# A change to a kernel

A Trainium2 kernel in raw Bass. Each change is traced through the code before it is run; then its result is given, and at the end why.

## The inputs

From the reference program:

~~~python
kernel_name = 'mk_metaformer_d2_conv_nchw768_r4_e2e7c2'
~~~

The reference program's inputs, by name, type and shape:

~~~text
x: float32 [16, 192, 16, 16]
L0_conv_Wg: float32 [16, 192, 192]
L0_conv_bg: float32 [16, 192]
L0_ffn_gate_w: float32 [192, 8]
L0_ffn_w_up: float32 [8, 192, 768]
L0_ffn_b_up: float32 [8, 768]
L0_ffn_w_down: float32 [8, 768, 192]
L0_ffn_b_down: float32 [8, 192]
L1_conv_Wq: float32 [192, 192]
L1_conv_Wk: float32 [192, 192]
L1_conv_Wv: float32 [192, 192]
L1_conv_Wb: float32 [192, 12]
L1_conv_Wo: float32 [192, 192]
L1_ffn_Wg: float32 [192, 8]
L1_ffn_W1: float32 [8, 192, 768]
L1_ffn_b1: float32 [8, 768]
L1_ffn_W2: float32 [8, 768, 192]
L1_ffn_b2: float32 [8, 192]
~~~

## The kernel

This version passes the check below. Parts that the changes do not touch are left out, as marked.

~~~python
from contextlib import ExitStack
import concourse.bass as bass
from concourse import mybir
F32 = mybir.dt.float32
F32R = mybir.dt.float32r
I32 = mybir.dt.int32
U32 = mybir.dt.uint32
ALU = mybir.AluOpType
ACT = mybir.ActivationFunctionType
AX_X = mybir.AxisListType.X
P = 128
def spread(ap, axis, n):
    wide = ap.unsqueeze(axis)
    shape = list(wide.shape)
    shape[axis] = n
    return wide.broadcast_to(shape)
def repeat(eng, trips, body):
    body(0)
    if trips > 1:
        with eng.Fori(1, trips) as i:
            body(i)
def repeat_to_last(eng, trips, body):
    body(0, True, trips == 1)
    if trips > 2:
        with eng.Fori(1, trips - 1) as i:
            body(i, False, False)
    if trips > 1:
        body(trips - 1, False, True)
def one(t, i):
    return t[:, bass.ds(i, 1), :].rearrange("p o c -> p (o c)")
def later(i):
    return not isinstance(i, int)
class Order:
    def __init__(self, eng, sem):
        self.eng, self.sem, self.base, self.k, self.it, self.per = eng, sem, 0, 0, 0, 0
    def mark(self, ins):
        ins.then_inc(self.sem, 1)
        self.k += 1
        return ins
    def wait(self):
        self.eng.wait_ge(self.sem, self.it * self.per + (self.base + self.k))
    def trip(self, i, per):
        self.it, self.per, self.k = i, per, 0
    def end_trip(self):
        assert self.k == self.per, f"the body leaves {self.k} marks"
    def leave(self, trips):
        self.base, self.k, self.it, self.per = self.base + self.per * trips, 0, 0, 0
def metaformer(nc, x, conv_w, conv_b, moe_args, delta_args, out, stages=9):
    B, C, H, W = x.shape
    L = H * W
    T = B * L
    NT = T // P
    CK = C // 2
    NG = conv_w.shape[0]
    GS = 4
    E = moe_args[0][0].shape[1]
    FF = moe_args[0][1].shape[2]
    FK = FF // P
    FH = FF // 2
    SLOT_TILES = 2 * NT + E - 1
    assert SLOT_TILES % 2 == 1
    REGION = T + P
    AHEAD = 2
    LISTED = SLOT_TILES + AHEAD
    with ExitStack() as top:
# ... lines 66 to 78 left out
        before = sb("before", [P, P])
# ... lines 80 to 91 left out
        with ExitStack() as c, nc.Block() as block:
            iota_i = sb("iota_i", [P, P], I32, c)
            @block.gpsimd
            def _(pool):
# ... lines 96 to 108 left out
                for dst, n, step, mult in ((expert_no, E, 1, 0), (tile_no, LISTED, 1, 0), (lane_no, 1, 0, 1)):
                    order.mark(pool.iota(iota_i[:, 0:n], pattern=[[step, n]], base=0, channel_multiplier=mult))
# ... lines 111 to 124 left out
        def group_stats(v, order, i):
# ... lines 126 to 133 left out
            order.mark(v.tensor_copy(mu_var[:, bass.ds(i * GS, GS), :], aggr[:]))
# ... lines 135 to 146 left out
        def moe(n, act_fn, w1, w2, b2, w_sem, w_full, ctx, load, next_eps):
# ... lines 148 to 157 left out
            Q = 4
            RING = 4
            with ExitStack() as rc:
                xn = sb(nm("xn"), [P, RING, Q, C], ctx=rc)
# ... lines 162 to 190 left out
                scattered = [sem(nm(f"scattered{u}_")) for u in range(RING)]
                TRIPS = NT // (RING * Q)
                with nc.Block() as block:
                    @block.sync
                    def _(sp):
                        sp.dma_start(gate[:], gate_w.rearrange("(k c) e -> c k e", k=2)).then_inc(gate_in, 16)
                    @block.tensor
                    def _(pe):
                        pe.wait_ge(gate_in, 16 * (n + 1))
                        def score(g, u):
                            pe.wait_ge(xn_ready, g * Q + Q)
                            for q in range(Q):
                                for k in range(2):
                                    last = pe.transpose(psT[:, k, q, :], xn[:, u, q, k * CK:(k + 1) * CK], ident[:])
# ... lines 205 to 211 left out
                        def body(i, first, last):
                            for u in range(RING):
                                pe.wait_ge(carry_ready, i * RING + (u + 1))
                                pe.matmul(psR[:, 0:Q * E], before[:], taken[:].rearrange("p q e -> p (q e)"),
                                          start=True, stop=False)
                                pe.matmul(psR[:, 0:Q * E], ones[:], carry[:, 0:Q, :].rearrange("p q e -> p (q e)"),
                                          start=False, stop=True).then_inc(rank_psum, 1)
                                if first and u == 0:
                                    score(1, 1)
                                if not (last and u >= RING - 2):
                                    score(i * RING + (u + 2), (u + 2) % RING)
# ... lines 223 to 227 left out
                    def _(act):
                        if load:
                            load(act)
                        def body(i):
                            for u in range(RING):
                                act.wait_ge(xnT_psum, i * RING + (u + 1))
                                act.activation(xnT[:], psT[:], ACT.Copy).then_inc(xnT_ready, 1)
                        repeat(act, TRIPS, body)
                        act.wait_ge(exp_in, n + 1)
                        act.activation(ex[:], ex[:], ACT.Exp).then_inc(exp_done, 1)
                    @block.gpsimd
                    def _(pool):
                        def body(i):
                            for u in range(RING):
                                pool.wait_ge(row_ready, i * RING + (u + 1))
                                pool.nop(nofuse=True)
                                for q in range(Q):
                                    for k in range(2):
                                        pool.indirect_dma_start(
                                            expert_rows, bass.IndirectOffsetOnAxis(row[:, u, q, k:k + 1], 0),
                                            xn[:, u, q, :], None).then_inc(scattered[u], 16)
                        repeat(pool, TRIPS, body)
                        pool.wait_ge(pad_ready, n + 1)
                        for e in range(E):
                            pool.indirect_dma_start(expert_rows, bass.IndirectOffsetOnAxis(pad[:, e:e + 1], 0),
# ... lines 253 to 257 left out
                    def _(v):
# ... lines 259 to 262 left out
                        def normalise(i, u, first):
# ... lines 264 to 266 left out
                            for q in range(Q):
                                tile = i * (RING * Q) + (u * Q + q)
                                at = bass.ds(tile, 1)
                                v.tensor_scalar(xn[:, at_ring, q, :], one(res, tile), mu_var[:, at, 0], rstd[:, at],
                                                ALU.subtract, ALU.mult).then_inc(xn_ready, 1)
                        def body(i, first, last):
                            order.trip(i, RING * (3 * Q + 11))
                            for u in range(RING):
# ... lines 275 to 277 left out
                                group = bass.ds(g * Q, Q)
# ... lines 279 to 292 left out
                                order.mark(v.tensor_tensor(
                                    chosen.rearrange("p q k e -> p (q k) e"), spread(expert_no[:], 1, 2 * Q),
                                    spread(idf[:].rearrange("p q k -> p (q k)"), 2, E), ALU.is_equal))
# ... lines 296 to 308 left out
                                order.mark(v.tensor_tensor(mine[:], spread(place[:], 2, 2), chosen, ALU.mult))
# ... lines 310 to 312 left out
                                order.mark(v.scalar_tensor_tensor(rowf[:], idf[:], float(REGION), rank[:, group, :],
                                                                  ALU.mult, ALU.add))
# ... lines 315 to 328 left out
                        step(v.scalar_tensor_tensor(padf[:], expert_no[:], float(REGION), total[:], ALU.mult, ALU.add))
# ... lines 330 to 335 left out
                        step(v.tensor_tensor_scan(upto[:], ones[:, 0:E], tiles[:], 0.0, ALU.mult, ALU.add))
                        step(v.tensor_tensor(base[:], upto[:], tiles[:], ALU.subtract))
                        step(v.tensor_scalar(base[:], base[:], float(P), None, ALU.mult))
                        step(v.tensor_tensor(wide[:], pick[:].rearrange("p t k e -> p (t k) e"), spread(base[:], 1, 2 * NT), ALU.mult))
# ... lines 340 to 342 left out
                        step(v.tensor_tensor(past[:], spread(tile_no[:], 2, E), spread(upto[:], 1, LISTED), ALU.is_ge))
                        step(v.tensor_reduce(lf[:, 0, :], past[:], AX_X, ALU.add))
                        step(v.tensor_tensor(skipped[:], past[:], spread(tiles[:], 1, LISTED), ALU.mult))
                        step(v.tensor_reduce(lf[:, 1, :], skipped[:], AX_X, ALU.add))
                        step(v.tensor_tensor(lf[:, 1, :], tile_no[:], lf[:, 1, :], ALU.subtract))
                        step(v.tensor_scalar(lf[:, 2, :], lf[:, 0, :], float(REGION // P), None, ALU.mult))
                        step(v.tensor_tensor(lf[:, 1, :], lf[:, 1, :], lf[:, 2, :], ALU.add))
                        step(v.tensor_scalar(lf[:, 3, :], lf[:, 0, :], float(E), None, ALU.is_lt))
                        step(v.tensor_tensor(lf[:, 0, :], lf[:, 0, :], lf[:, 3, :], ALU.mult))
                        step(v.tensor_tensor(lf[:, 1, :], lf[:, 1, :], lf[:, 3, :], ALU.mult))
# ... lines 353 to 356 left out
                        step(v.tensor_tensor(wide[:].rearrange("p (t k) e -> p t k e", k=2), pick[:], spread(ex[:], 2, 2), ALU.mult))
                        step(v.tensor_reduce(prob[:].rearrange("p t k -> p (t k)"), wide[:], AX_X, ALU.add))
                        step(v.tensor_tensor(prob[:], prob[:], spread(den[:], 2, 2), ALU.mult))
                        dve_leaves(order)
            with ExitStack() as tc:
# ... lines 362 to 375 left out
                x_in = [sem(nm(f"x_in{u}_")) for u in range(2)]
                y_out = [sem(nm(f"y_out{u}_")) for u in range(2)]
# ... lines 378 to 381 left out
                def split_weights(eng, e):
                    for k in range(2):
                        n_k = CK + 1 - k
                        eng.tensor_copy(w1_hi[0:n_k, k, e, :], w1[0:n_k, k, e, :]).then_inc(split, 1)
                        eng.wait_ge(split, 4 * e + 2 * k + 1)
                        eng.tensor_tensor(w1[0:n_k, k, e, :].bitcast(F32R), w1[0:n_k, k, e, :],
                                          w1_hi[0:n_k, k, e, :].bitcast(F32), ALU.subtract).then_inc(split, 1)
                with nc.Block() as block:
                    @block.sync
                    def _(sp):
                        def load(tile, u):
                            r = sp.value_load(listed[0:1, 1, bass.ds(tile, 1)], min_val=0, max_val=E * REGION // P - 1)
                            sp.dma_start(xt[:, u, :], rows_of_tiles[bass.ds(r, 1), :, :].rearrange("t p c -> (t p) c")).then_inc(x_in[u], 16)
                        for u in range(2):
                            load(u, u)
                        def store(tile, u):
                            sp.wait_ge(y_ready, tile + 1)
                            sp.nop(nofuse=True)
                            sp.dma_start(out_tiles[bass.ds(tile, 1), :, :].rearrange("t p c -> (t p) c"), y[:, u, :]).then_inc(y_out[u], 16)
                        def body(i):
                            for u in range(2):
                                sp.wait_ge(xT_psum, i * 2 + (u + 1))
                                load(i * 2 + (u + 2), u)
                                if later(i) or u:
                                    store(i * 2 + (u - 1), 1 - u)
                        repeat(sp, TRIPS, body)
                        store(LAST - 1, 1)
                        store(LAST, 0)
                        for u in range(2):
                            sp.wait_ge(x_in[u], 16 * (TRIPS + 1))
                            sp.wait_ge(y_out[u], 16 * (TRIPS + 1 - u))
                    @block.tensor
                    def _(pe):
                        pe.wait_ge(w_sem, w_full)
                        pe.wait_ge(ones_set, 1)
                        def turn_x(tile, u, trip):
                            pe.wait_ge(x_in[u], trip * 16 + 16)
# ... lines 419 to 421 left out
                        def expert(tile):
                            return pe.value_load(listed[0:1, 0, bass.ds(tile, 1)], min_val=0, max_val=E - 1)
                        def up(tile, u, e, first=False):
# ... lines 425 to 428 left out
                            for f in range(2):
                                cols = slice(f * FH, (f + 1) * FH)
                                for k in range(2):
                                    n_k = CK + 1 - k
                                    pe.matmul(psU[:, f, 0:FH], xT_hi[0:n_k, u, k, :], w1_hi[0:n_k, k, bass.ds(e, 1), cols],
                                              start=k == 0, stop=False)
                                    pe.matmul(psU[:, f, 0:FH], xT_hi[0:n_k, u, k, :], w1[0:n_k, k, bass.ds(e, 1), cols].bitcast(F32R),
                                              start=False, stop=False)
                                    last = pe.matmul(psU[:, f, 0:FH], xT_lo[0:CK, u, k, :], w1_hi[0:CK, k, bass.ds(e, 1), cols],
# ... lines 438 to 451 left out
                        def down(tile, u, e, first=False):
# ... lines 453 to 455 left out
                            for k in range(FK):
                                last = pe.matmul(psY[:, 0:C], hT[:, u, k, :], w2[:, k, bass.ds(e, 1), :],
                                                 start=k == 0, stop=k == FK - 1)
                            last.then_inc(y_psum, 1)
                        def body(i):
                            for u in range(2):
                                tile = i * 2 + u
                                e_next, e = expert(tile + 1), expert(tile)
                                turn_hidden(tile, u, first=not later(i) and not u)
                                pe.wait_ge(x_lo_ready, tile + 2)
                                turn_x(tile + 2, u, i + 1)
                                up(tile + 1, 1 - u, e_next)
                                down(tile, u, e, first=not later(i) and not u)
                        repeat(pe, TRIPS, body)
# ... lines 470 to 473 left out
                    def _(act):
# ... lines 475 to 483 left out
                        def body(i):
                            for u in range(2):
                                act.wait_ge(up_psum, i * 2 + (u + 1))
                                turn(i * 2 + (u + 2), u)
                                hidden(i * 2 + (u + 1), 1 - u)
                        repeat(act, TRIPS, body)
                    @block.vector
                    def _(v):
                        v.tensor_copy(xT_hi[CK:CK + 1, :, 0, :], spread(ones[CK:CK + 1, :], 1, 2)).then_inc(ones_set, 1)
# ... lines 493 to 503 left out
                        def add_bias(tile, u, stored):
                            e = v.value_load(listed[0:1, 0, bass.ds(tile, 1)], min_val=0, max_val=E - 1)
# ... lines 506 to 508 left out
                            v.tensor_tensor(y[:, u, :], psY[:, 0:C], b2[:, bass.ds(e, 1), :].rearrange("p o c -> p (o c)"), ALU.add).then_inc(y_ready, 1)
                        def body(i):
                            for u in range(2):
                                tile = i * 2 + u
                                copy_hidden(tile, u)
                                x_rest(tile + 2, u)
                                add_bias(tile, u, i if later(i) else None)
                        repeat(v, TRIPS, body)
# ... lines 517 to 519 left out
                    def _(pool):
                        pool.wait_ge(split, 4)
                        for e in range(1, E):
                            split_weights(pool, e)
            with ExitStack() as gc:
                got = sb(nm("got"), [P, 4, 2, C], ctx=gc)
                at_idx = sb(nm("at_idx"), [P, 4, 2], U32, ctx=gc)
                gathered = [sem(nm(f"gathered{u}_")) for u in range(4)]
# ... lines 528 to 534 left out
                with nc.Block() as block:
                    @block.gpsimd
                    def _(pool):
                        def body(i):
                            for u in range(4):
                                pool.wait_ge(idx_set, i * 4 + (u + 1))
                                pool.nop(nofuse=True)
                                for k in range(2):
                                    pool.indirect_dma_start(got[:, u, k, :], None, slot_out,
                                                            bass.IndirectOffsetOnAxis(at_idx[:, u, k:k + 1], 0)).then_inc(gathered[u], 16)
                        repeat(pool, TRIPS, body)
                    @block.vector
                    def _(v):
# ... lines 548 to 550 left out
                        def body(i, first, last):
                            order.trip(i, GS + (STATS_MARKS if next_eps else 0))
                            for u in range(4):
                                at = bass.ds(i * 4 + u, 1)
                                v.wait_ge(gathered[u], i * 32 + 32)
                                order.mark(v.scalar_tensor_tensor(one(res, i * 4 + u), got[:, u, 0, :], prob[:, at, 0], one(res, i * 4 + u),
                                                                  ALU.mult, ALU.add))
                                order.wait()
                                v.scalar_tensor_tensor(one(res, i * 4 + u), got[:, u, 1, :], prob[:, at, 1], one(res, i * 4 + u),
                                                       ALU.mult, ALU.add).then_inc(added, 1)
# ... lines 561 to 574 left out
                    if next_eps:
                        @block.scalar
                        def _(act):
                            deviations_act(act, next_eps)
                    else:
                        @block.tensor
                        def _(pe):
                            for b in range(B):
                                pe.wait_ge(added, 2 * b + 2)
                                if b >= 2:
                                    pe.wait_ge(o_copied, b - 1)
                                for k in range(2):
                                    for s in range(2):
                                        last = pe.transpose(ps_o[:, b % 2, k, s * P:(s + 1) * P],
                                                            res[:, 2 * b + s, k * CK:(k + 1) * CK], ident[:])
                                last.then_inc(o_turned, 1)
                        @block.scalar
                        def _(act):
                            def body(i):
                                for b in range(2):
                                    act.wait_ge(o_turned, i * 2 + (b + 1))
                                    if later(i):
                                        act.wait_ge(o_out[b], i * 32)
                                    act.activation(oc[:, b, :, :], ps_o[:, b, :, :], ACT.Copy).then_inc(o_copied, 1)
                            repeat(act, TRIPS, body)
                        @block.sync
                        def _(sp):
                            def body(i):
                                for b in range(2):
                                    sp.wait_ge(o_copied, i * 2 + (b + 1))
                                    sp.nop(nofuse=True)
                                    for k in range(2):
                                        sp.dma_start(out[bass.ds(i * 2 + b, 1), k * CK:(k + 1) * CK, :, :].rearrange("b c h w -> (b c) (h w)"),
                                                     oc[:, b, k, :]).then_inc(o_out[b], 16)
                            repeat(sp, TRIPS, body)
                            for b in range(2):
                                sp.wait_ge(o_out[b], 32 * TRIPS)
        def delta(ctx):
# ... lines 613 to 640 left out
            at = 0
            def cut(n):
                nonlocal at
                at += n
                return area3[:, at - n:at]
# ... lines 646 to 649 left out
            assert at <= AREA3
# ... lines 651 to 669 left out
            kk_out = [sem(f"kk_out{u}_") for u in range(2)]
# ... lines 671 to 677 left out
            def expand_keys(eng, hb, k, c, ready):
# ... lines 679 to 681 left out
                eng.tensor_tensor(k_blk[:, n % 4, :, :].rearrange("c p (h t) -> c p h t", h=HC),
                                  spread(wqT[:, k, 8 * c:8 * c + 8, 0:K], 2, HC), spread(blocks[:], 1, 8),
                                  ALU.mult).then_inc(ready, 1)
            SOLVE_HEADS, OUT_HEADS = 3, 4
            POOL_PRODUCTS = K - 1 + K
            def solve_product(eng, f, i, lo, hi):
                return eng.tensor_tensor(tmp[:, lo * X * i:hi * X * i].rearrange("p (h x j) -> p h x j", h=hi - lo, x=X),
                                         spread(kp[:, f, i, lo:hi, 0:i], 2, X),
                                         z[:, 0:i, f * C + lo * X:f * C + hi * X].rearrange("p j (h x) -> p h x j", x=X), ALU.mult)
            def out_product(eng, f, m, i, lo, hi):
                n_j = 2 * m + 2
                at = i * CK * n_j
                return eng.tensor_tensor(tmp[:, at + lo * D * n_j:at + hi * D * n_j].rearrange("p (h e j) -> p h e j", h=hi - lo, e=D),
                                         spread(kp[:, f, K + 2 * m + i, lo:hi, 0:n_j], 2, D),
                                         uo_sys[:, f, 0:n_j, lo * D:hi * D].rearrange("p j (h e) -> p h e j", h=hi - lo), ALU.mult)
            with nc.Block() as block:
                @block.gpsimd
                def _(pool):
# ... lines 700 to 708 left out
                    with pool.Fori(0, HALVES) as hb:
# ... lines 710 to 721 left out
                        pool.tensor_tensor(kp[:, 1, 0:K, :, :], kp[:, 1, 0:K, :, :], spread(beta[:, :, HC:NH], 3, K), ALU.mult).then_inc(S["masked"], 1)
# ... lines 723 to 741 left out
                def _(sp):
# ... lines 743 to 745 left out
                    for hf in range(HALVES * 2):
                        for j in range(4):
                            for b in range(2):
                                sp.dma_start(yk_rows[hf, :, X * j + K:X * j + X, b * C:(b + 1) * C],
                                             spread(zeros[0:NCH, :], 1, K)).then_inc(S["z_rows"], 16)
                    sp.wait_ge(S["z_rows"], 16 * HALVES * 2 * 4 * 2)
                    with sp.Fori(0, HALVES) as hb:
                        def key_rows(f, b, j, part):
                            lo = (2 * b + part) * CK
                            return yk_rows[bass.ds(hb * 2 + f, 1), :, X * j:X * j + K, lo:lo + CK].rearrange("o n x c -> (o n) x c")
# ... lines 756 to 762 left out
                        for f in range(2):
                            sc = hb * 2 + f
                            for c in range(NC // 2):
# ... lines 766 to 768 left out
                                sp.dma_start(kq_rows[bass.ds(hb * 2 + f, 1), 4 * c:4 * c + 4, :, :].rearrange("o g p c -> (o p) g c"),
# ... lines 770 to 776 left out
                            chunk_rows = kq_rows[bass.ds(hb * 2 + f, 1), :, :, :].rearrange("o g (j x) c -> (o g j) x c", j=4)
# ... lines 778 to 780 left out
                        for f in range(2):
# ... lines 782 to 791 left out
                            def load(n, u):
                                sp.dma_start(yk[:, u, :, :].rearrange("p b m -> p (b m)"),
                                             yk_rows[bass.ds(hb * 2 + f, 1), bass.ds(n, 1), :, :].rearrange("o n p m -> (o n p) m")).then_inc(yk_in[u], 16)
                            for u in range(2):
                                load(u, u)
                            def chunks(i, more):
                                for u in range(2):
                                    sp.wait_ge(S["uo_ready"], sc * (2 * NCH) + (i * 4 + (2 * u + 2)))
                                    sp.nop(nofuse=True)
                                    sp.dma_start(uo_rows[bass.ds(hb * 2 + f, 1), bass.ds(i * 2 + u, 1), :, :, :].rearrange("o n b p m -> (o n p) b m"),
# ... lines 802 to 813 left out
                            for b in range(2):
                                for j in range(4):
                                    p0 = (b * 4 + j) * NCH
                                    sp.dma_start(uo_sys[p0:p0 + NCH, f, :, :].rearrange("p x c -> p (x c)"),
                                                 uo_rows[bass.ds(hb * 2 + f, 1), :, b, X * j:X * j + X, :].rearrange("o n x c -> (o n) (x c)")).then_inc(S["uo_in"], 16)
                @block.tensor
                def _(pe):
# ... lines 821 to 917 left out
                def _(act):
                    with act.Fori(0, HALVES) as hb:
# ... lines 920 to 946 left out
                        for f in range(2):
# ... lines 948 to 960 left out
                            with act.Fori(0, NCH // 2) as i:
                                for u in range(2):
                                    act.wait_ge(S["wq_free"], sc * (NCH + 2) + (i * 2 + (u + 1)))
                                    act.activation(wq_n[:, u, :, :], wqT[:, f, :, :].rearrange("c (b n) x -> c b n x", n=NCH)[:, :, bass.ds(i * 2 + u, 1), :].rearrange("c b o x -> c b (o x)"),
# ... lines 965 to 970 left out
                def _(v):
                    order = dve_order(v)
                    v.nop().then_inc(S["half_open"], 1)
                    with v.Fori(0, HALVES) as hb:
# ... lines 975 to 979 left out
                        for g in range(4):
# ... lines 981 to 984 left out
                            for q in range(4):
                                tile = hb * HT + (4 * g + q)
                                v.tensor_scalar(tn[:, u, q, :], one(res, tile), mu_var[:, bass.ds(tile, 1), 0], rstd[:, bass.ds(tile, 1)],
                                                ALU.subtract, ALU.mult).then_inc(S["t_ready"], 1)
                            v.wait_ge(S["t_ready"], hb * 16 + (4 * g + 4))
                            four = res[:, bass.ds(hb * HT + 4 * g, 4), :]
# ... lines 991 to 993 left out
                        for g in range(8):
                            sq = tmp[:, 0:4 * C].rearrange("p (t c) -> p t c", t=2)
                            v.wait_ge(S["proj_act"], hb * (2 * K) + 4 * (g + 1))
                            step(v.tensor_tensor(sq, qkv[:, 2 * g:2 * g + 2, 0:2 * C], qkv[:, 2 * g:2 * g + 2, 0:2 * C], ALU.mult))
# ... lines 998 to 1001 left out
                        for g in range(4):
                            four = heads(qkv[:, 4 * g:4 * g + 4, 0:2 * C])
                            v.tensor_tensor(four, four, spread(ss[:, 4 * g:4 * g + 4, :], 3, D), ALU.mult).then_inc(S["norms"], 1)
                        v.wait_ge(S["gates"], hb + 1)
                        v.wait_ge(S["norms"], hb * 5 + 5)
                        order.mark(v.tensor_tensor(zv[:, :, :, :, 0], heads(qkv[:, :, 2 * C:3 * C]), spread(beta[:], 3, D), ALU.mult))
                        order.mark(v.tensor_tensor(zv[:, :, :, :, 1], heads(qkv[:, :, C:2 * C]), spread(beta[:], 3, D), ALU.mult))
# ... lines 1009 to 1016 left out
                        step(v.tensor_tensor(kp[:, 0, 0:K, :, :], kp[:, 0, 0:K, :, :], spread(beta[:, :, 0:HC], 3, K), ALU.mult))
# ... lines 1018 to 1054 left out
                        def scan(f, beside_update, between_states, beside_products):
# ... lines 1056 to 1059 left out
                            for n in range(NCH):
# ... lines 1061 to 1064 left out
                                for s in range(2):
                                    at = slice(64 * s, 64 * s + 64)
                                    v.wait_ge(S["ws_psum"], sc * (2 * NCH) + (2 * n + s + 1))
                                    v.tensor_tensor(uo[at, u, :, :], yk[at, u, :, 0:CK],
                                                    bank[at, 4 + s, 0:C].rearrange("x (b c) -> x b c", b=2), ALU.subtract).then_inc(S["uo_ready"], 1)
                                v.nop().then_inc(S["wq_free"], 1)
                                beside_update(n)
                                for s in range(2):
                                    v.wait_ge(S["s_psum"], sc * (2 * NCH) + (2 * n + s + 1))
                                    v.tensor_tensor(s_blk[:, 2 * s:2 * s + 2, f::2, :],
                                                    bank[0:CK, 2 * s:2 * s + 2, 0:4 * CK].rearrange("c j (g m) -> c j g m", g=4)[:, :, f::2, :],
                                                    spread(spread(blocks[:].rearrange("c h d -> c (h d)"), 1, 2), 1, 2), ALU.mult).then_inc(S["s_ready"], 1)
# ... lines 1077 to 1121 left out
        def load_experts(eng, n, w1, w2, b2, done):
            _, up, b_up, down, b_down = moe_args[n]
            for k in range(2):
                eng.dma_start(w1[0:CK, k, :, :], up[:, k * CK:(k + 1) * CK, :].rearrange("e c f -> c e f")).then_inc(done, 16)
            eng.dma_start(w1[CK:CK + 1, 0, :, :], b_up.rearrange("(o e) f -> o e f", o=1)).then_inc(done, 16)
            for k in range(FK):
                eng.dma_start(w2[:, k, :, :], down[:, k * P:(k + 1) * P, :].rearrange("e p d -> p e d")).then_inc(done, 16)
            eng.dma_start(b2[:].rearrange("p e c -> p (e c)"), b_down.rearrange("e d -> (e d)").partition_broadcast(P)).then_inc(done, 16)
        LOADS = 16 * (2 + 1 + FK + 1)
        with ExitStack() as m0:
            w1 = sb("w1_0", [CK + 1, 2, E, FF], ctx=m0)
            w2 = sb("w2_0", [P, FK, E, C], ctx=m0)
            b2 = sb("b2_0", [P, E, C], ctx=m0)
            w_in = sem("w_in0")
            with ExitStack() as a:
                xc = sb("xc", [CK, 2, T], ctx=a)
                xn = sb("xn", [CK, 2, T], ctx=a)
                BLK = 512
                NB = T // BLK
                GRP = 4
                sq = sb("sq", [CK, 2, 2, BLK], ctx=a)
                sd = sb("sd", [CK, 2, BLK], ctx=a)
                w_raw = sb("w_raw", [CK, 2, 2, C], ctx=a)
                w_T = sb("w_T", [CK, 2, 2, C], ctx=a)
                bias = sb("bias", [CK, 2, NG], ctx=a)
                (bias_in, mean_psum, centred, sq_ready, var_psum, sd_ready, rs_ready, normed, wT_psum, wT_ready,
                 conv_psum, conv_done) = [sem(s) for s in (
                    "bias_in", "mean_psum", "centred", "sq_ready", "var_psum", "sd_ready", "rs_ready", "normed",
                    "wT_psum", "wT_ready", "conv_psum", "conv_done")]
                x_in = [sem(f"images_in{g}") for g in range(NB // 2)]
                def images_there(eng, i, q):
                    if not later(i):
                        if q % 2 == 0:
                            eng.wait_ge(x_in[q // 2], 32)
                    elif q == 0:
                        for g in range(GRP // 2, NB // 2):
                            eng.wait_ge(x_in[g], 32)
                w_raw_in = [sem(f"w_raw_in{u}") for u in range(2)]
                with ExitStack() as s1:
                    ps_mean = ps("ps_mean", [CK, GRP, BLK], ctx=s1)
                    ps_var = ps("ps_var", [CK, GRP, BLK], ctx=s1)
                    with nc.Block() as block:
                        @block.sync
                        def _(sp):
                            n_img = 2 * BLK // L
                            for g in range(NB // 2):
                                b = g * n_img
                                for k in range(2):
                                    sp.dma_start(xc[:, k, b * L:(b + n_img) * L].rearrange("c (b l) -> c b l", b=n_img),
                                                 x[b:b + n_img, k * CK:(k + 1) * CK, :, :].rearrange("b c h w -> c b (h w)")).then_inc(x_in[g], 16)
# ... lines 1172 to 1182 stand in the diff
                                    if later(i) or q >= 2:
                                        act.wait_ge(var_psum, i * GRP + (q - 1))
                                    act.activation(sq[:, q % 2, :, :], xn[:, :, bass.ds((i * GRP + q) * BLK, BLK)], ACT.Square).then_inc(sq_ready, 1)
                                    act.wait_ge(var_psum, i * GRP + (q + 1))
                                    if later(i) or q >= 2:
                                        act.wait_ge(normed, i * GRP + (q - 1))
                                    act.activation(sd[:, q % 2, :], ps_var[:, q, :], ACT.Sqrt, bias=eps[1e-6][0:CK, 0:1]).then_inc(sd_ready, 1)
                            repeat(act, NB // GRP, body)
                        @block.tensor
                        def _(pe):
                            def body(i):
                                for q in range(GRP):
                                    images_there(pe, i, q)
                                    if later(i):
                                        pe.wait_ge(centred, i * GRP + (q - 3))
                                    for k in range(2):
                                        last = pe.matmul(ps_mean[:, q, :], mean_w[:], xc[:, k, bass.ds((i * GRP + q) * BLK, BLK)],
                                                         start=k == 0, stop=k == 1)
                                    last.then_inc(mean_psum, 1)
                                for q in range(GRP):
                                    pe.wait_ge(sq_ready, i * GRP + (q + 1))
                                    for k in range(2):
                                        last = pe.matmul(ps_var[:, q, :], mean_w[:], sq[:, q % 2, k, :], start=k == 0, stop=k == 1)
                                    last.then_inc(var_psum, 1)
                            repeat(pe, NB // GRP, body)
                        @block.vector
                        def _(v):
                            def body(i):
                                for q in range(GRP):
                                    at = bass.ds((i * GRP + q) * BLK, BLK)
                                    images_there(v, i, q)
                                    v.wait_ge(mean_psum, i * GRP + (q + 1))
                                    v.tensor_tensor(xn[:, :, at], xc[:, :, at], spread(ps_mean[:, q, :], 1, 2), ALU.subtract).then_inc(centred, 1)
                                for q in range(GRP):
                                    at = bass.ds((i * GRP + q) * BLK, BLK)
                                    v.wait_ge(sd_ready, i * GRP + (q + 1))
                                    v.reciprocal(sd[:, q % 2, :], sd[:, q % 2, :]).then_inc(rs_ready, 1)
                                    v.wait_ge(rs_ready, i * GRP + (q + 1))
                                    v.tensor_tensor(xn[:, :, at], xn[:, :, at], spread(sd[:, q % 2, :], 1, 2), ALU.mult).then_inc(normed, 1)
                            repeat(v, NB // GRP, body)
                with ExitStack() as s2:
                    ps_w = ps("ps_w", [CK, 2, 512], ctx=s2)
                    ps_c = ps("ps_c", [CK, 2, 512], ctx=s2)
                    def places(t, k, gh, gw):
                        v = t[:, k, :].rearrange("c (r i w j) -> c r i w j", i=GS, w=W // GS, j=GS)
                        return v[:, :, bass.ds(gh, 1), :, gw].rearrange("c r o w -> c (r o) w")
                    with nc.Block() as block:
                        @block.sync
                        def _(sp):
                            def body(i):
                                for j in range(GS):
                                    u = j % 2
                                    if later(i) or j >= 2:
                                        sp.wait_ge(wT_psum, i * GS + (j - 1))
                                    sp.dma_start(w_raw[:, u, :, :], conv_w[bass.ds(i * GS + j, 1), :, :].rearrange("o (k p) c -> p (o k) c", k=2)).then_inc(w_raw_in[u], 16)
                            repeat(sp, GS, body)
                        @block.tensor
                        def _(pe):
                            def turn(i, j):
                                u = j % 2
                                pe.wait_ge(w_raw_in[u], i * 32 + (16 * (j // 2) + 16))
                                if later(i) or i or j >= 2:
                                    pe.wait_ge(wT_ready, i * GS + (j - 1))
                                for k in range(2):
                                    for o in range(2):
                                        last = pe.transpose(ps_w[:, u, k * C + o * CK:k * C + (o + 1) * CK],
                                                            w_raw[:, u, o, k * CK:(k + 1) * CK], ident[0:CK, 0:CK])
                                last.then_inc(wT_psum, 1)
                            def body(i, first, last_trip):
                                for j in range(GS):
                                    u = j % 2
                                    if j < GS - 1:
                                        turn(i, j + 1)
                                    elif not last_trip:
                                        turn(i + 1, 0)
                                    pe.wait_ge(wT_ready, i * GS + (j + 1))
                                    if not first or j >= 2:
                                        pe.wait_ge(conv_done, i * (2 * GS) + 2 * (j - 1))
                                    for o in range(2):
                                        for k in range(2):
                                            last = pe.matmul(ps_c[:, u, o * B * 16:(o + 1) * B * 16], w_T[:, u, k, o * CK:(o + 1) * CK],
                                                             places(xn, k, i, j), start=k == 0, stop=k == 1)
                                    last.then_inc(conv_psum, 1)
# ... lines 1266 to 1268 left out
                        def _(act):
                            def body(i):
                                for j in range(GS):
                                    act.wait_ge(wT_psum, i * GS + (j + 1))
                                    if later(i) or j >= 2:
                                        act.wait_ge(conv_psum, i * GS + (j - 1))
                                    act.activation(w_T[:, j % 2, :, :], ps_w[:, j % 2, 0:2 * C].rearrange("c (k o) -> c k o", k=2), ACT.Copy).then_inc(wT_ready, 1)
                            repeat(act, GS, body)
                        @block.vector
                        def _(v):
                            v.wait_ge(bias_in, 32)
                            def body(i):
                                for j in range(GS):
                                    v.wait_ge(conv_psum, i * GS + (j + 1))
                                    for o in range(2):
                                        v.scalar_tensor_tensor(
                                            places(xc, o, i, j), ps_c[:, j % 2, o * B * 16:(o + 1) * B * 16].rearrange("c (r w) -> c r w", w=W // GS),
                                            bias[:, o, bass.ds(i * GS + j, 1)], places(xc, o, i, j), ALU.add, ALU.add).then_inc(conv_done, 1)
                            repeat(v, GS, body)
                with ExitStack() as s3:
                    ps_t = ps("ps_t", [P, 4, 512], ctx=s3)
                    turned, copied = sem("turned"), sem("copied")
                    with nc.Block() as block:
                        @block.tensor
                        def _(pe):
                            for t in range(NT):
                                if t >= GS:
                                    pe.wait_ge(copied, t - 3)
                                for k in range(2):
                                    last = pe.transpose(ps_t[:, t % 4, k * CK:(k + 1) * CK], xc[:, k, t * P:(t + 1) * P], ident[0:CK, 0:CK])
                                last.then_inc(turned, 1)
                        @block.vector
                        def _(v):
                            order = dve_order(v)
                            def body(i):
                                order.trip(i, STATS_MARKS)
                                v.wait_ge(copied, i * GS + GS)
                                if later(i):
                                    order.wait()
                                group_stats(v, order, i)
                            repeat(v, NT // GS, body)
                            order.leave(NT // GS)
                            deviations_dve(v, order)
                            dve_leaves(order)
                        @block.scalar
                        def _(act):
                            def body(i):
                                for u in range(GS):
                                    act.wait_ge(turned, i * GS + (u + 1))
                                    act.activation(one(res, i * GS + u), ps_t[:, u, 0:C], ACT.Copy).then_inc(copied, 1)
                            repeat(act, NT // GS, body)
                            deviations_act(act, 1e-5)
            if stages >= 2:
                moe(0, ACT.Gelu, w1, w2, b2, w_in, LOADS, m0, None, 1e-6)
# ... lines 1323 to 1325 left out
        if stages >= 4:
            with ExitStack() as m1:
                w1 = sb("w1_1", [CK + 1, 2, E, FF], ctx=m1)
                w2 = sb("w2_1", [P, FK, E, C], ctx=m1)
                b2 = sb("b2_1", [P, E, C], ctx=m1)
                w_in = sem("w_in1")
                moe(1, ACT.Relu, w1, w2, b2, w_in, LOADS, m1, lambda eng: load_experts(eng, 1, w1, w2, b2, w_in), None)
# ... lines 1333 to 1354 left out
~~~

## The check

Each version is built for the chip and then run in the instruction-level simulator with its race detector on. The run must end, and the outputs must be finite and agree with the reference within bounds. A version can fail by a data race, a semaphore race, a deadlock, NaN or inf, wrong values, a read of memory that it has not written, or a refusal by the build. The simulator fills memory that was never written with NaN and refuses most reads of bytes that still belong to an earlier tile.

## Change 1, to the kernel above

~~~diff
--- before.py
+++ after.py
@@ -1172,11 +1172,11 @@
                             with nc.allow_non_contiguous_dma("a small bias"):
                                 for k in range(2):
                                     sp.dma_start(bias[:, k, :], conv_b[:, k * CK:(k + 1) * CK].rearrange("g c -> c g")).then_inc(bias_in, 16)
+                            for g in range(NB // 2):
+                                sp.wait_ge(x_in[g], 32)
+                            load_experts(sp, 0, w1, w2, b2, w_in)
                         @block.scalar
                         def _(act):
-                            for g in range(NB // 2):
-                                act.wait_ge(x_in[g], 32)
-                            load_experts(act, 0, w1, w2, b2, w_in)
                             def body(i):
                                 for q in range(GRP):
                                     act.wait_ge(centred, i * GRP + (q + 1))
~~~

### Trace

1. The diff has one hunk in the first normalisation block (s1).
- Added to the SP body, after the two `bias` DMAs: the loop `sp.wait_ge(x_in[g], 32)` over `g in range(NB // 2)` and `load_experts(sp, 0, w1, w2, b2, w_in)`. Touches semaphores `x_in[g]` and `w_in`, and SBUF tensors `w1`, `w2`, `b2`.
- Removed from the head of the ACT body: the same waits on `x_in[g]` and the same `load_experts` call. No shapes, banks or allocations change.

2. Can SP meet its new waits? Each `x_in[g]` is raised by `sp.dma_start(xc[...], x[...]).then_inc(x_in[g], 16)` for k = 0 and 1. That gives 32 for g = 0, for a middle g and for g = NB//2 − 1. All of these DMAs are issued earlier in SP's own stream and read only the input `x`, with no wait ahead of them. So the waits end when the images land, and no cycle can form.

3. Is 32 an ambiguous value? No other printed line raises this `x_in` list; the `x_in` inside `moe` is a separate list made with `nm(f"x_in{u}_")`. The value 32 is the full count of both DMAs. The Trainium skill, "DMA: Bandwidth & Descriptors", states that only the full increment means the data has landed, and warns about partial counts on a shared semaphore. SP waits for the total, so no mix of partial increments satisfies it. The semaphores are not cleared in the printed lines.

4. Are the DMAs in `load_experts` legal on SP? They are `w1[0:CK, k]` twice, `w1[CK:CK + 1, 0]`, `w2[:, k]` FK times, and `b2` from a `partition_broadcast(P)` source. The same page states that DMAs from SP and from ACT are both HWDGE, and that cast and accumulate need GpSimd. None of these calls asks for accumulate or transpose. Dtypes and access patterns are untouched by the hunk, so the descriptor path does not change. The call sits at the indentation of the `with nc.allow_non_contiguous_dma` line, outside it, just as the ACT call was outside it.

5. Count on `w_in`: 2 + 1 + FK + 1 DMAs at 16 each, equal to `LOADS = 16 * (2 + 1 + FK + 1)`. The call is still made once. PE reads the weights after `pe.wait_ge(w_sem, w_full)` with `w_full = LOADS`. The waits on `w_sem` ahead of `split_weights` and of `add_bias`'s read of `b2` are left out. They depend on the semaphore value, not on the issuing queue, and the value is unchanged.

6. The waits removed from ACT are `x_in[0..NB//2 − 1] >= 32`. Does ACT touch `xc` or rely on them otherwise? In s1 ACT reads `xn` (Square), `ps_var` and `eps`, and writes `sq` and `sd`.
- Trip i = 0, q = 0: `act.wait_ge(centred, 1)` follows DVE's write of `xn` block 0. DVE itself passes `images_there(v, 0, 0)`, which waits `x_in[0] >= 32`, and `mean_psum >= 1`.
- q = 2: `centred >= 3`, `var_psum >= 1` before reusing `sq[:, 0]`, and `normed >= 1` before reusing `sd[:, 0]`.
- Trip i = 1, q = 0: `centred >= 5`; PE and DVE waited for `x_in[2..]` through the `elif q == 0` branch. The last trip uses `centred >= NB`.
ACT never names `xc`, and every `xn` read keeps its own `centred` wait.

7. ACT now starts earlier. Does that open a PSUM or in-place hazard? Before, ACT stood still until all images landed, and every wait of ACT's was therefore also ordered after the image DMAs. Now block 0 may be squared while group 3 is in flight. DVE's in-place `xn *= sd` on block q waits `sd_ready`, which follows `var_psum`, which follows `sq_ready`, so the Square read is complete. ACT reads `ps_var[:, q]`, 512 fp32, one bank per q, after `var_psum >= i*4 + q + 1`. PE rewrites that bank in trip i+1 after `sq_ready >= (i+1)*4 + q + 1`, raised by a later ACT instruction. This chain never passed through `x_in`.

8. Could the weight DMAs overwrite bytes in use? `w1`, `w2`, `b2` are allocated in `m0` before `xc` and the other `a` tensors, so they are disjoint from them. The earlier setup block's `iota_i` bytes may be reused. SP reaches the new DMAs behind the same `x_in` waits that gated ACT, and SP already writes `xc` in this block. The ordering at the block boundary is builder code and is not printed.

9. Neighbours on SP: ahead are the `bias` DMAs on `bias_in`; behind, in s2, the `w_raw` DMAs on `w_raw_in[u]`. Those have their own semaphores and destinations, so completion order against the weight loads does not matter. At worst they arrive later. `w_in` was left unwaited at the end of s1 on ACT, and is left so on SP, until `moe`.

10. Weighing: no count, operand or allocation changes, and no read lost its ordering. The riskiest new access is ACT's earlier read of `xn`, closed by `act.wait_ge(centred, i * GRP + (q + 1))`. Next is SP's write of `w1`/`w2`, closed for PE by `pe.wait_ge(w_sem, w_full)`. The version is expected to pass.

Verdict before the run: it passes the check (chance of passing: 94 in 100).

### Result

The version failed with a data race.

~~~text
RaceCondition: Single-core race (core 0)
READ(xc) without proper synchronization with prior op WRITE(xc) that updates images_in2 to 16, but this READ only waited on images_in2 >= 0. The prior op is SDMA packets on HWDGE queue of SP (qSPDynamicHW) engines 0,1,2,3,4,5,6,7,8,9,10,11,12,13,14,15 (#4 on engine 0).
Prior Instruction I-95 :  SP DMACopy out=[dt.float32@xc_set+2048:[[8192, 96], [256, 4], [1, 256]]] in=[dt.float32@in_x_dram_set+393216:[[256, 96], [49152, 4], [1, 256]]] queue=qSPDynamicHW mode=Copy oob_is_err=True cce_op=AluOpType.bypass single_packet=False ant_dge_precooked=True  update:S[images_in2]+=16
Current Instruction I-194 :  PE Matmult wait:S[images_in0]>=32 out=[dt.float32@ps_mean_set:[[2048, 96], [1, 512]]] in=[dt.float32@xc_set+2048:[[8192, 96], [1, 512]], dt.float32@mean_w_set:[[96, 96], [1, 96]]] start_tensor_calc=True stop_tensor_calc=False tile_size=(128, 128) tile_position=(0, 0) 
~~~

## Trying a fix

The message sets the write of `xc` by group 2 (`images_in2`, element 2048, images from 8) against PE's `ps_mean` matmul. T is 4096, so element 2048 with k = 0 is block 4: trip 1, q = 0. That matmul waits on `images_in0`, so `i` was the plain integer 1 in the loop of one trip. `images_there` then skipped its `elif` and waited for `x_in[q // 2]`, the groups of trip 0. Formerly ACT waited for every group before its first `sq_ready`, and PE passes `sq_ready` in trip 0; moving the waits to SP removed that cover. An integer `i` must select its own group, `(i * GRP + q) // 2`. Mending `images_there` serves PE and DVE, and leaves ACT free, as the change intended. No other printed wait picks its image group by `q` alone.

~~~diff
--- before.py
+++ after.py
@@ -1153,5 +1153,5 @@
                     if not later(i):
                         if q % 2 == 0:
-                            eng.wait_ge(x_in[q // 2], 32)
+                            eng.wait_ge(x_in[(i * GRP + q) // 2], 32)
                     elif q == 0:
                         for g in range(GRP // 2, NB // 2):
~~~

Trip 0 keeps groups 0 and 1; trip 1 now waits for groups 2 and 3 at q = 0 and q = 2, on PE and DVE alike. The largest index is 3, within the four semaphores, and each full count is 32. The groups come from SP before any other wait of its own, so no cycle arises. The skipped `centred` wait in trip 1 stays covered by `sq_ready` of 4. The remaining risk is some other order that ACT's old waits supplied. Chance of passing: 91 in 100.

The patched version passed the check.

The pass bears out that trip 1's index was a plain int, since the edited line is not reached with any other index; it was not run on a chip. The patch cures the race and keeps the whole change. The same type test skips other s1 waits in that trip. PE's `centred` wait is one, as the forecast grants, and it is covered by PE's trip-0 `sq_ready` waits. ACT's `var_psum` and `normed` waits behind `if later(i) or q >= 2` are skipped at q = 0 and 1. The first is covered by ACT's own trip-0 wait for `var_psum` of 4, the second by ACT's wait for `centred` of 5, which DVE raises after its trip-0 `normed` instructions.

## Why change 1 failed

The Trainium skill, "DMA: Bandwidth & Descriptors", gives the rule: only the full semaphore count, not a partial one, means that a DMA's data has landed. Before the change, ACT's waits ahead of its first Square supplied that order to PE and DVE indirectly; afterwards no s1 wait of theirs did so for the later image groups. A chip could therefore read `xc` before it lands (not run).

The trace in hindsight. Step 6 went wrong: "PE and DVE waited for `x_in[2..]` through the `elif q == 0` branch". It took `later(1)` as true without checking, although `later` tests the type, `not isinstance(i, int)`, and not the value.

The trip count could be bounded from the code. The slice `ps_c[:, u, o * B * 16:(o + 1) * B * 16]` in 512 columns gives B ≤ 16, and 16 positions per image for each of the 16 places (`i`, `j`) give L = 256. So NB ≤ 8, and `Fori` runs once at most. How `Fori` treats one trip is not printed, but the step closed on it as fact.

Step 6 also asked only whether ACT needed the removed waits. Step 7 noted that ACT's waits had been "ordered after the image DMAs" but did not follow `sq_ready` from ACT to PE's trip-1 read of `xc`. Step 10's "no read lost its ordering" is false.

To carry over. When waits on DMA semaphores move off an engine, list the readers on other engines that were ordered through that engine's later increments, and confirm that each is still ordered behind the full count on every trip, by a wait of its own or through another engine. Where a wait is gated by a test of the loop index's type, such as `later(i)`, work out the trip count and test both branches for a loop that runs once.
